# A change to a kernel

A Trainium2 kernel in raw Bass. Each change is traced through the code before it is run; then its result is given, and at the end why.

## The inputs

From the reference program:

~~~python
kernel_name = 'mk_conv_attn_hybrid_d4_conv_nchw128_r2_2c6f0f'
~~~

The reference program's inputs, by name, type and shape:

~~~text
x: float32 [8, 64, 32, 32]
L0_conv_w_theta: float32 [32, 64]
L0_conv_w_phi: float32 [32, 64]
L0_conv_w_g: float32 [32, 64]
L0_conv_w_last: float32 [64, 32]
L1_conv_w_d: float32 [64, 64, 9]
L1_conv_b_d: float32 [64]
L1_conv_w_u: float32 [64, 64, 9]
L1_conv_b_u: float32 [64]
L1_conv_w_r: float32 [64, 64, 9]
L1_conv_b_r: float32 [64]
L1_conv_w_l: float32 [64, 64, 9]
L1_conv_b_l: float32 [64]
L2_attn_Wq: float32 [512, 64]
L2_attn_Wk: float32 [512, 64]
L2_attn_Wv: float32 [512, 64]
L2_attn_Wu: float32 [64, 512]
L2_attn_bu: float32 [64]
L2_ffn_sigma: float32 [16]
L2_ffn_phi: float32 [2048, 16]
L2_ffn_M_u: float32 [4, 3, 64, 64]
L2_ffn_M_phi_plus: float32 [4, 16, 64, 64]
L2_ffn_M_phi_minus: float32 [4, 16, 64, 64]
L2_ffn_log_weights: float32 [4]
L2_ffn_gumbel: float32 [4]
L3_attn_Wq: float32 [64, 64]
L3_attn_bq: float32 [64]
L3_attn_Wk: float32 [64, 64]
L3_attn_bk: float32 [64]
L3_attn_Wv: float32 [64, 64]
L3_attn_bv: float32 [64]
L3_attn_Wo: float32 [64, 64]
L3_attn_bo: float32 [64]
L3_ffn_gate_w: float32 [32, 64]
L3_ffn_gate_b: float32 [32]
L3_ffn_weight1: float32 [32, 65, 256]
L3_ffn_weight2: float32 [32, 257, 64]
~~~

## The kernel

This version passes the check below. Parts that the changes do not touch are left out, as marked.

~~~python
import numpy as np
from contextlib import ExitStack
import concourse.bass as bass
from concourse import mybir
from concourse.alu_op_type import AluOpType as ALU
F32 = mybir.dt.float32
BF16 = mybir.dt.bfloat16
F16 = mybir.dt.float16
ACT = mybir.ActivationFunctionType
AX = mybir.AxisListType
ds = bass.ds
B, C, H, W = 8, 64, 32, 32
T = H * W
P = 2 * C
G = B // 2
HALF = (slice(0, C), slice(C, P))
BANK = 512
TAPS = 9
PAIRS = W // 2
# ... lines 20 to 25 stand in the diff
    def sb(name, shape, dt=F32):
        return ctx.enter_context(nc.sbuf_tensor(name, shape, dt))
    def pb(name, shape, dt=F32):
        return ctx.enter_context(nc.psum_tensor(name, shape, dt))
    def sem(name):
        return nc.alloc_semaphore(name=name)
    return sb, pb, sem
def setup_stage(nc, m, ins):
    WARM = 24
    with ExitStack() as ctx:
        sb, pb, sem = open_pools(nc, ctx)
        w_in, ident_ok, zeroed, const_ok, warm = sem("w_in"), sem("ident_ok"), sem("pads_zeroed"), sem("const_ok"), sem("warmed")
        warm_ps = pb("warm_ps", [P, P])
        with nc.Block() as block:
            def load_x(eng, p):
                for q in range(2):
                    eng.dma_start(m.x[HALF[p], 2 * q:2 * q + 2, :], ins["x"][4 * q + p:4 * q + 4:2].rearrange("g c h w -> c g (h w)")).then_inc(m.x_in[q], 16)
            @block.sync
            def _(sp):
                sp.dma_start(m.w_proj[2 * CB:3 * CB, :], ins["L0_conv_w_g"]).then_inc(w_in, 16)
                sp.dma_start(m.w_last[:, :], ins["L0_conv_w_last"]).then_inc(w_in, 16)
                load_x(sp, 0)
            @block.scalar
            def _(act):
                act.dma_start(m.w_proj[0:CB, :], ins["L0_conv_w_theta"]).then_inc(w_in, 16)
                act.dma_start(m.w_proj[CB:2 * CB, :], ins["L0_conv_w_phi"]).then_inc(w_in, 16)
                load_x(act, 1)
                act.wait_ge(w_in, 64)
            @block.tensor
            def _(pe):
                pe.wait_ge(ident_ok, 1)
                for n in range(WARM):
                    mm = nc.tensor.matmul(warm_ps[:, :], m.ident[:, :], m.ident[:, :], start=True, stop=True)
                mm.then_inc(warm, 1)
            @block.gpsimd
            def _(pool):
                nc.gpsimd.memset(m.ident[:, :], 0.0).then_inc(zeroed, 1)
                nc.gpsimd.memset(m.average[:, :], 0.0).then_inc(zeroed, 1)
                pool.wait_ge(zeroed, 2)
                nc.gpsimd.affine_select(out=m.ident[:, :], in_=m.ident[:, :], compare_op=ALU.not_equal, fill=1.0,
                                        base=0, pattern=[[-1, P]], channel_multiplier=1).then_inc(ident_ok, 1)
                pool.wait_ge(ident_ok, 1)
                for p in range(2):
                    nc.gpsimd.memset(m.average[HALF[p], p * C:(p + 1) * C], 1.0 / C).then_inc(const_ok, 1)
            @block.vector
            def _(dve):
# ... lines 72 to 76 left out
                nc.vector.tensor_tensor(m.centre[:, :], m.ident[:, :], m.average[:, :], ALU.subtract)
                nc.vector.tensor_copy(m.ident_bf[:, :], m.ident[:, :])
CB = C // 2
QUAD = 4
NQ = B // QUAD
def nonlocal_stage(nc, m, extra):
    NB = T // P
# ... lines 84 to 88 left out
    with ExitStack() as ctx:
        sb, pb, sem = open_pools(nc, ctx)
# ... lines 91 to 93 left out
        vt = scratch[:, 2 * NQ * T:2 * NQ * T + NB * B * CB].rearrange("p (k b c) -> p k b c", k=NB, b=B)
# ... lines 95 to 98 left out
        last = sb("nl_last", [P, QUAD, C])
# ... lines 100 to 126 left out
        with nc.Block() as block:
            @block.gpsimd
            def _(pool):
                nc.gpsimd.memset(proj[:, :, :, :], 0.0).then_inc(cleared, 1)
                nc.gpsimd.memset(last[:, :, :], 0.0).then_inc(cleared, 1)
# ... lines 132 to 144 left out
                for par in range(2):
                    for p in range(2):
                        nc.gpsimd.tensor_copy(
                            m.rows[HALF[par], :, p::2, PADP:PADP + PAIRS].rearrange("c h g q -> c g h q"),
# ... lines 149 to 151 left out
            def _(pe):
                for p in range(2):
                    mm = nc.tensor.matmul(ps[2][HALF[p], 0:3 * CB], m.w_proj[:, :], m.ident[0:3 * CB, 0:3 * CB], start=True, stop=True)
                mm.then_inc(wt_ok, 1)
                for im in range(QUAD):
                    mm = nc.tensor.matmul(ps[3][rows_of(im), 0:C], m.w_last[:, :], m.ident[0:C, 0:C], start=True, stop=True)
# ... lines 158 to 178 left out
                def score(s):
                    q, k, pair = s // (2 * NB), s // 2 % NB, s % 2
# ... lines 181 to 189 left out
                    for j, im in enumerate((2 * pair, 2 * pair + 1)):
# ... lines 191 to 200 left out
                def score_t(u):
                    q, c, k = u // (NH * NB), u // NB % NH, u % NB
                    out = [ring[(2 * u + im // 2) % 3][:, (im % 2) * BANK:(im % 2 + 1) * BANK] for im in range(QUAD)]
                    def shifted(pair, start):
                        for im in (2 * pair, 2 * pair + 1):
# ... lines 206 to 242 left out
                def output(w, pair):
                    pe.wait_ge(y_c, w + 1)
                    use_out()
                    for im in (2 * pair, 2 * pair + 1):
                        for par in range(2):
                            mm = nc.tensor.matmul(o_ps[HALF[par], (im % 2) * BANK // 2:(im % 2 + 1) * BANK // 2], last[:, im, :], heads[w % 2][:, par::2],
                                                  start=True, stop=True)
                    mm.then_inc(o_ok, 1)
                def turn_scale(w):
# ... lines 252 to 254 left out
                    for k in range(NB // NH):
                        mm = nc.tensor.matmul(o_ps[:, k * P:(k + 1) * P], wide[:, q, c * NB // NH + k, :, :].rearrange("p i c -> p (i c)"), m.ident[:, :],
# ... lines 257 to 285 left out
            def _(act):
                act.wait_ge(lt_ok, 1)
                act.wait_ge(cleared, 4)
                for im in range(QUAD):
                    nc.scalar.copy(last[rows_of(im), im, :], ps[3][rows_of(im), 0:C]).then_inc(lt_c, 1)
                act.wait_ge(q_ok, 1)
                nc.scalar.copy(theta[0], ps[0][:, :]).then_inc(q_act, 1)
                act.wait_ge(q_act, 1)
                nc.scalar.copy(theta_b[HALF[1], 0, :], theta[0][HALF[0], :]).then_inc(q_act, 1)
                act.wait_ge(q_ok, 3)
                nc.scalar.copy(theta[1], ps[2][:, :]).then_inc(q_act, 1)
                for n in range(ROWS):
                    s, j = n // 2, n % 2
                    q, k, im = n // (NB * QUAD), n // QUAD % NB, n % QUAD
                    if n == 2:
                        act.wait_ge(v_ok, 1)
                        nc.scalar.copy(vt[:, :, 0:QUAD, :].rearrange("p k (g a) c -> p k g (a c)", g=2), ps[2][:, :].rearrange("p (g k c) -> p k g c", g=2, k=NB)).then_inc(v_c, 1)
# ... lines 303 to 307 left out
                for j in range(2 * UNITS):
                    u, pair = j // 2, j % 2
                    act.wait_ge(t_ok, j + 1)
                    if u >= 2 and pair == 0:
                        act.wait_ge(a_ok, u - 1)
                    nc.scalar.activation(probs_t[u % 2][:, 2 * pair:2 * pair + 2, :].rearrange("p a n -> p (a n)"), ring[j % 3][:, :], ACT.Exp).then_inc(p_ok, 1)
            @block.vector
            def _(dve):
# ... lines 316 to 328 left out
                def cut(q):
# ... lines 330 to 332 left out
                    nc.vector.tensor_tensor(rest[:, q, :, :], nmax[:, q, :, :], pieces[:, q, :, :, 0], ALU.subtract).then_inc(cut_step, 1)
# ... lines 334 to 336 left out
                    nc.vector.tensor_tensor(pieces[:, q, :, :, 2], rest[:, q, :, :], pieces[:, q, :, :, 1], ALU.subtract).then_inc(cut_ok, 1)
# ... lines 338 to 343 left out
                for n in range(ROWS):
                    s, j = n // 2, n % 2
                    q, k, im = n // (NB * QUAD), n // QUAD % NB, n % QUAD
                    if n == 2:
                        dve.wait_ge(v_ok, 2)
                        nc.vector.tensor_copy(vt[:, :, QUAD:B, :].rearrange("p k (g a) c -> p k g (a c)", g=2), ps[3][:, :].rearrange("p (g k c) -> p k g c", g=2, k=NB)).then_inc(v_c, 1)
# ... lines 350 to 361 left out
                scale(1)
                uses = 0
                def use_out():
                    nonlocal uses
                    uses += 1
                    dve.wait_ge(o_ok, uses)
                def take_shift(c):
                    use_out()
                    nc.vector.tensor_copy(shift_t[1][:, c * BANK:(c + 1) * BANK], o_ps).then_inc(turn_c, 1)
                    dve.wait_ge(turn_c, c + 2)
                    dve.sem_inc(o_c, 1)
                def take_scale(w):
                    use_out()
                    nc.vector.tensor_copy(scale_t[w % 2][:, :], o_ps).then_inc(o_c, 1)
                def take_heads(w):
                    dve.wait_ge(a_ok, NB * (w + 1))
                    if w >= 2:
                        dve.wait_ge(o_ok, first_out[w - 2] + 1)
                    dve.wait_ge(o_c, scale_use[w])
                    nc.vector.tensor_tensor(heads[w % 2][:, :], y_ps, scale_t[w % 2][:, :], ALU.mult).then_inc(y_c, 1)
                def add(w, pair):
                    q, c = w // NH, w % NH
                    use_out()
                    dst = m.rows[:, c * H // NH:(c + 1) * H // NH, QUAD * q + 2 * pair:QUAD * q + 2 * pair + 2, PADP:PADP + PAIRS]
                    nc.vector.tensor_tensor(dst, o_ps.rearrange("p (b h q) -> p h b q", b=2, h=H // NH), dst, ALU.add).then_inc(o_c, 1)
                dve.wait_ge(placed, 4)
                scale_use, first_out = [], []
                for w in range(GROUPS_Y):
                    if w:
                        first_out.append(uses + 1)
                        add(w - 1, 0)
                        add(w - 1, 1)
                    if w == 0:
                        take_shift(0)
                    take_scale(w)
                    scale_use.append(uses)
                    if w == 0:
                        take_shift(1)
                    take_heads(w)
                add(GROUPS_Y - 1, 0)
                add(GROUPS_Y - 1, 1)
            extra(block)
def conv_passes(nc, m, lines, first, tag, extra, beside=None):
    LINES = H
# ... lines 406 to 418 stand in the diff
            return n if n <= FWD else 2 * FWD - n
        def taps_of(n):
            return first if n <= FWD else first + 1
        with nc.Block() as block:
            @block.tensor
            def _(pe):
                if beside is not None:
                    beside.tensor_first(pe)
                for n in range(1, FWD + BWD + 1):
                    odd = n % 2
# ... lines 429 to 444 stand in the diff
                        beside.tensor(pe, n)
            @block.vector
            def _(dve):
                for k in range(2):
                    nc.vector.memset(high[k][:, :, :], 0.0).then_inc(padded, 1)
                    nc.vector.memset(low[k][:, :, :], 0.0).then_inc(padded, 1)
                dve.wait_ge(padded, 4)
# ... lines 452 to 474 stand in the diff
            def _(act):
# ... lines 476 to 498 stand in the diff
        return self.grid[:, ds(pair * 2 + par, 1), :, PADP:PADP + PAIRS].rearrange("p l b q -> p (l b) q")
    def fetch(self, copy, dst, pair, par):
        return copy(dst, self.at(pair, par))
    refetch = fetch
    def keep(self, copy, line, pair, par):
# ... lines 504 to 509 stand in the diff
        return self.cols[:, ds(pair * 2 + par, 1), :, PADP:PADP + PAIRS].rearrange("p l b q -> p (l b) q")
    def column(self, pair, par, hp):
        return self.rows[HALF[par], hp::2, :, ds(PADP + pair, 1)].rearrange("c r b a -> c b (r a)")
    def token(self, pair, par, hp, p):
        x = self.x[HALF[p], :, :].rearrange("c g (r a w) -> c g r a w", a=2, w=W)
        return x[:, :, :, hp, ds(pair * 2 + par, 1)].rearrange("c g r w -> c g (r w)")
    def fetch(self, copy, dst, pair, par):
        for hp in range(2):
            last = copy(dst[HALF[hp], :, :], self.column(pair, par, hp))
        return last
    def refetch(self, copy, dst, pair, par):
        return copy(dst, self.at(pair, par))
# ... lines 522 to 531 stand in the diff
        def others(block, saved, n):
            weights.stores(block)
            spectral_mixing(nc, m, block, mixing_step, weights)
        conv_passes(nc, m, RowLines(m), 0, "v", others, weights)
def horizontal_passes(nc, m):
    lines = ColumnLines(m)
    def ends(block, saved, n):
        @block.gpsimd
        def _(pool):
            for hp in range(2):
                for p in range(2):
                    src = m.rows[HALF[0], hp::2, p::2, PADP:PADP + 1].rearrange("c r g a -> c g (r a)")
# ... lines 544 to 549 stand in the diff
    TP = BANK // P
    AHEAD = 3
    with ExitStack() as ctx:
        sb, pb, sem = open_pools(nc, ctx)
        square = [sb(f"square{tag}{k}", [P, 2 * TP, C]) for k in range(2)]
        var, dev, inv = (sb(f"{n}{tag}", [P, N, 2 * TP]) for n in ("var", "dev", "inv"))
        scaled = [sb(f"scaled{tag}{k}", [P, 2 * TP, C]) for k in range(2)] if by_token is None else None
        centred = [pb(f"centred{tag}{k}", [P, 2 * TP, C]) for k in range(AHEAD + 1)]
        back = [pb(f"back{tag}{k}", [P, BANK]) for k in range(2)]
        cen_ok, sq_ok, var_ok, dev_ok, inv_ok, scaled_ok, back_ok, out_ok = (sem(n + tag) for n in (
            "centred_ready", "square_ready", "var_ready", "dev_ready", "inv_ready", "scaled_ready", "turned_back", "normed_ready"))
        def scaled_piece(u):
            return scaled[u % 2][:, :, :] if by_token is None else by_token(u)
        with nc.Block() as block:
            @block.tensor
            def _(pe):
                def centre(u):
                    if u > AHEAD:
                        pe.wait_ge(scaled_ok, u - AHEAD)
                    for j in range(TP):
                        mm = nc.tensor.matmul(centred[u % (AHEAD + 1)][:, 2 * j:2 * j + 2, :].rearrange("p a c -> p (a c)"),
                                              m.x_flat[:, u * BANK + j * P:u * BANK + (j + 1) * P], m.centre[:, :], start=True, stop=True)
                    mm.then_inc(cen_ok, 1)
                for u in range(AHEAD):
                    centre(u)
                for u in range(N):
                    if u + AHEAD < N:
                        centre(u + AHEAD)
                    pe.wait_ge(scaled_ok, u + 1)
                    if u >= 2:
                        pe.wait_ge(out_ok, u - 1)
                    for j in range(TP):
                        mm = nc.tensor.transpose(back[u % 2][:, j * P:(j + 1) * P], scaled_piece(u)[:, 2 * j:2 * j + 2, :].rearrange("p a c -> p (a c)"), m.ident[:, :])
                    mm.then_inc(back_ok, 1)
            @block.scalar
            def _(act):
                for u in range(N + AHEAD):
                    if u < N:
                        act.wait_ge(cen_ok, u + 1)
                        if u >= 2:
                            act.wait_ge(var_ok, u - 1)
                        nc.scalar.activation(square[u % 2][:, :, :], centred[u % (AHEAD + 1)][:, :, :], ACT.Square).then_inc(sq_ok, 1)
                    if 1 <= u <= N:
                        act.wait_ge(var_ok, u)
                        nc.scalar.activation(dev[:, u - 1, :], var[:, u - 1, :], ACT.Sqrt, bias=m.eps[:, 0:1], scale=1.0 / C).then_inc(dev_ok, 1)
                    if u >= AHEAD:
                        act.wait_ge(back_ok, u - AHEAD + 1)
                        nc.scalar.copy(out_piece(u - AHEAD), back[(u - AHEAD) % 2][:, :].rearrange("p (c n) -> p c n", n=P)).then_inc(out_ok, 1)
            @block.vector
            def _(dve):
                for u in range(N + 1):
                    if u < N:
                        dve.wait_ge(sq_ok, u + 1)
                        nc.vector.tensor_reduce(var[:, u, :], square[u % 2][:, :, :], axis=AX.X, op=ALU.add).then_inc(var_ok, 1)
                    if u:
# ... lines 605 to 609 left out
                        nc.vector.tensor_tensor(scaled_piece(u - 1), centred[(u - 1) % (AHEAD + 1)][:, :, :],
# ... lines 611 to 660 left out
def window_attention_stage(nc, m, phi_rows):
# ... lines 662 to 666 left out
    with ExitStack() as ctx:
        sb, pb, sem = open_pools(nc, ctx)
        queries = sb("queries", [P, 2, NW, HP, SUB])
        xt = [sb(f"win_xt{k}", [P, 4, P]) for k in range(RING)]
        before = sb("win_before", [WINDOW, P])
# ... lines 672 to 682 left out
        (padded, q_ok, q_act, q_dve, s_ok, cleared, sub_ok, p_ok, pt_ok, pt_act, pt_dve, z_ok, max_ok, sum_ok, inv_ok, n_ok,
         zt_c, o_ok, o_c) = (sem("w_" + n) for n in (
             "padded", "queries", "queries_act", "queries_dve", "scores", "before_cleared", "shifted", "probs", "probs_turned", "pt_act", "pt_dve",
             "heads", "max", "sum", "inv", "normed", "heads_taken", "out", "added"))
# ... lines 687 to 694 left out
        with nc.Block() as block:
# ... lines 696 to 711 left out
            def _(pool):
                nc.gpsimd.memset(before[:, :], 0.0).then_inc(cleared, 1)
                nc.gpsimd.memset(probs[:, :, KEYS:C], 0.0).then_inc(padded, 1)
# ... lines 715 to 722 left out
            def _(pe):
# ... lines 724 to 731 left out
                def scores(i):
# ... lines 733 to 740 left out
                    for p in range(2):
                        for jj in range(2):
                            for high in range(2):
                                for c in range(2):
                                    for r in range(2):
                                        j = 4 * high + 2 * jj + c
                                        mm = nc.tensor.matmul(scored[HALF[c], r, 4 * p + 2 * jj + high, :], queries[HALF[r], p, j, :, :].rearrange("p h n -> p (h n)"),
                                                              image(p, r)[HALF[r], i, j * SUB:j * SUB + KEYS], start=False, stop=True, skip_group_check=True)
                    mm.then_inc(s_ok, 1)
                def turn_probs(i):
# ... lines 751 to 754 left out
                    else:
                        pe.wait_ge(padded, 1)
                    for r in range(2):
                        for p in range(2):
                            for jj in range(2):
                                v = 8 * r + 4 * p + 2 * jj
                                mm = nc.tensor.transpose(t_ps[:, r, p, jj, :], probs[:, v:v + 2, :].rearrange("p a n -> p (a n)"), m.ident[:, :])
# ... lines 762 to 769 left out
                def attend(i):
# ... lines 771 to 775 left out
                    for p in range(2):
                        for t in range(4):
                            for high in range(2):
                                rows = slice(high * C, high * C + KEYS)
                                for r in range(2):
                                    mm = nc.tensor.matmul(z_ps[HALF[r], high, p, t, :, :].rearrange("p h n -> p (h n)"), xt[i % RING][rows, t, p * C:(p + 1) * C],
# ... lines 782 to 832 left out
            def _(dve):
# ... lines 834 to 841 left out
                def shift(i):
# ... lines 843 to 845 left out
                    for r in range(2):
                        some = slice(r * NT // 2, (r + 1) * NT // 2)
                        nc.vector.tensor_tensor(shifted[:, some, :], scored[:, r, :, :], rmax[:, some].to_broadcast([P, NT // 2, KEYS]), ALU.subtract).then_inc(sub_ok, 1)
                def sums(i):
# ... lines 850 to 852 left out
                    nc.vector.tensor_reduce(rsum[:, :], probs[:, :, 0:KEYS], axis=AX.X, op=ALU.add).then_inc(sum_ok, 1)
# ... lines 854 to 858 left out
                def add(i):
                    dve.wait_ge(o_ok, i + 1)
                    x = m.x_flat[:, i * CHUNK:(i + 1) * CHUNK]
                    nc.vector.scalar_tensor_tensor(out=x, in0=o_ps, scalar=m.win_bias[:, 0:1], in1=x, op0=ALU.add, op1=ALU.add).then_inc(o_c, 1)
                def body(i):
                    if loops(i, 1):
                        largest(i + 1)
                    if loops(i, -1):
                        add(i - 1)
# ... lines 868 to 881 left out
                add(LAST)
# ... lines 883 to 903 left out
def spectral_stage(nc, m):
# ... lines 905 to 909 left out
    with ExitStack() as ctx:
        sb, pb, sem = open_pools(nc, ctx)
# ... lines 912 to 922 left out
        (u_ok, apart_ok, ar_set, zero, ut_ok, ut_hi, ut_c, p_ok, p_c, ar_ok, mix_ok, o_c) = (sem("st_" + n) for n in (
            "u", "apart", "taps_stacked", "zeroed", "ut", "ut_high", "ut_taken", "shared", "shared_taken", "ar_done", "mixed", "added"))
# ... lines 925 to 930 left out
        def turned(g, part):
            bank = t_ps[:, :] if g or part == 0 else o_ps[:, part - 1, :, :].rearrange("p b n -> p (b n)")
            n = len(PARTS[part])
            return bank[:, 0:n * SPAN].rearrange("p (i a b c) -> p b i a c", i=n, a=2, b=2)
# ... lines 935 to 943 left out
        with nc.Block() as block:
# ... lines 945 to 955 left out
            def _(pool):
                for g in range(G):
# ... lines 958 to 961 left out
                    nc.gpsimd.tensor_tensor(du[:, ::-1], source[:, 0:SPAN], source[:, SPAN:2 * SPAN], ALU.subtract).then_inc(u_ok, 1)
# ... lines 963 to 979 left out
            def _(pe):
                def turn(g, part):
# ... lines 982 to 984 left out
                    for n, s in enumerate(PARTS[part]):
                        for par in range(2):
                            src = u if s < SPANS else du
                            first = (SPAN * (SPANS - 1 - s) if s < SPANS else 0) + 1 - par
                            mm = nc.tensor.transpose(turned(g, part)[:, :, n, par, :], src[:, first:first + SPAN - 1:2], m.ident[:, :])
                    mm.then_inc(ut_ok, 1)
                def product(out, g, j, b, s, table, lo, first, last):
                    for n, (hu, hf) in enumerate(PRODUCTS):
                        for a in range(2):
                            mm = nc.tensor.matmul(out[HALF[a], :, :], ut[g % 2][:, hu, b, s, a, :],
                                                  table[:, hf, 2 * j:2 * j + 2, lo + 1 - a:lo + 1 - a + SPAN],
                                                  start=first and n == 0, stop=last and n == len(PRODUCTS) - 1, skip_group_check=True)
# ... lines 997 to 1039 left out
                def autoregressive(g):
# ... lines 1041 to 1046 left out
                    for late in range(2):
                        for seg, (lo, cnt) in enumerate(SEGMENTS):
                            for par in range(2):
                                first = (0 if late else AR - 1) + lo + par
                                bank = (lo // (T // 2), par)
                                mm = nc.tensor.matmul(out_of(lo, cnt, par), ar[:, SCALES - 1 - seg, late, :],
                                                      apart[:, :, first:first + cnt - 1:2], start=bank not in opened, stop=False, skip_group_check=True)
                                opened.add(bank)
# ... lines 1055 to 1083 left out
            def _(act):
                def take_high(g, part):
                    act.wait_ge(ut_ok, len(PARTS) * g + part + 1)
                    nc.scalar.copy(tokens(g, 0, part), turned(g, part)).then_inc(ut_hi, 1)
                for later in parts_at(0, -1):
                    take_high(*later)
                for g in range(G):
                    for j in range(KP):
                        for later in parts_at(g, j):
                            take_high(*later)
                        for b in range(2):
# ... lines 1095 to 1097 left out
                            for r in range(2):
                                act.wait_ge(y_ok[r], done + 1)
                                nc.scalar.copy(sums[:, :, b, summed(r)], y_ps[r][:, :, :]).then_inc(y_c[r], 1)
# ... lines 1101 to 1103 left out
                            nc.scalar.copy(shared[done % 2][:, :, :], p_ps[:, :, :]).then_inc(p_c, 1)
            @block.vector
            def _(dve):
                def take_low(g, part):
                    dve.wait_ge(ut_hi, len(PARTS) * g + part + 1)
                    nc.vector.tensor_tensor(tokens(g, 1, part), turned(g, part), tokens(g, 0, part), ALU.subtract).then_inc(ut_c, 1)
                for later in parts_at(0, -1):
                    take_low(*later)
                for g in range(G):
                    for j in range(KP):
                        for later in parts_at(g, j):
                            take_low(*later)
                        for b in range(2):
# ... lines 1117 to 1120 left out
                            for r, op in ((2, ALU.add), (3, ALU.subtract)):
# ... lines 1122 to 1124 left out
                    for b in range(2):
                        for par in range(2):
                            x = m.x[HALF[b], g, par::2].rearrange("c (h n) -> c h n", h=2)
                            last = nc.vector.tensor_tensor(x, o_ps[HALF[par], :, b, :], x, ALU.add)
                    last.then_inc(o_c, 1)
# ... lines 1130 to 1134 left out
def linear_attention_stage(nc, m, ins):
# ... lines 1136 to 1139 left out
    with ExitStack() as ctx:
        sb, pb, sem = open_pools(nc, ctx)
# ... lines 1142 to 1151 left out
        (kv_ok, kv_c, ke_ok, mn_ok, phi_ok, s_ok, s_c, ksum, q_ok, qe_ok, pq_ok, v_ok, d_ok, h_ok, t_ok, t_c, o_ok, o_c, ones_ok) = (
            sem("l_" + n) for n in ("kv", "kv_taken", "key_exp", "key_min", "phi_k", "sums", "sums_masked", "key_sums", "q", "q_exp", "phi_q", "heads",
                                    "den", "normed", "turned", "turned_taken", "out", "added", "ones"))
        def tiles(u):
            return range(u * HT4, (u + 1) * HT4)
        with nc.Block() as block:
# ... lines 1158 to 1161 left out
            def _(pe):
# ... lines 1163 to 1191 left out
                for g in range(G):
# ... lines 1193 to 1203 left out
                    for n, half in enumerate(HALVES):
# ... lines 1205 to 1207 left out
                        for t in range(HT4):
                            mm = nc.tensor.transpose(s_ps[half][:, t * P:(t + 1) * P], heads[:, half * HT4 + t, :], m.ident[:, :])
# ... lines 1210 to 1222 left out
            def _(act):
# ... lines 1224 to 1237 left out
                for g in range(G):
                    if g + 1 < G:
                        exp_queries(g + 1)
                    for n, half in enumerate(HALVES):
# ... lines 1242 to 1244 left out
                        nc.scalar.copy(heads_t[:, half * BANK:(half + 1) * BANK], s_ps[half][:, :]).then_inc(t_c, 1)
# ... lines 1246 to 1248 left out
            def _(dve):
                def take_keys(u):
# ... lines 1251 to 1253 left out
                    nc.vector.tensor_tensor(kv[u % 2][:, :, 0:2 * P], big[u % 2][:, :, :],
                                            m.lin_rows[:, :, :].rearrange("p a (b c) -> p b (a c)", b=1).to_broadcast([P, HT4, 2 * P]), ALU.add).then_inc(kv_c, 1)
                def phi_keys(u):
                    dve.wait_ge(mn_ok, u + 1)
                    nc.vector.scalar_tensor_tensor(out=kv[u % 2][:, :, 0:P], in0=kv[u % 2][:, :, 0:P], scalar=0.0, in1=key_e[u % 2][:, :, :],
                                                   op0=ALU.max, op1=ALU.add).then_inc(phi_ok, 1)
# ... lines 1260 to 1263 left out
                def phi_queries(g):
                    dve.wait_ge(qe_ok, 2 * g + 2)
                    nc.vector.scalar_tensor_tensor(out=q_e[g % 2][:, :], in0=q_e[g % 2][:, :], scalar=1.0, in1=q_r[g % 2][:, :],
                                                   op0=ALU.min, op1=ALU.add).then_inc(pq_ok, 1)
# ... lines 1268 to 1276 left out
                for g in range(G):
                    for n, half in enumerate(HALVES):
                        part = inv[:, half * HT4:(half + 1) * HT4, :]
                        dve.wait_ge(v_ok, 2 * g + n + 1)
                        nc.vector.tensor_scalar(part, big[half][:, :, P:P + NH], m.eps[:, 0:1], None, ALU.add).then_inc(d_ok, 1)
# ... lines 1282 to 1291 left out
                    for n, c in enumerate(HALVES):
                        dve.wait_ge(o_ok, 2 * g + n + 1)
                        x = m.x_flat[:, g * T + c * BANK:g * T + (c + 1) * BANK]
                        nc.vector.scalar_tensor_tensor(out=x, in0=big[0][:, 2 * c:2 * c + 2, :].rearrange("p a c -> p (a c)"), scalar=m.lin_bias[:, 1:2], in1=x,
                                                       op0=ALU.add, op1=ALU.add).then_inc(o_c, 1)
# ... lines 1297 to 1303 left out
QUADS = B // 4
def expert_stage(nc, m, ins, out):
    with ExitStack() as ctx:
        sb, pb, sem = open_pools(nc, ctx)
# ... lines 1308 to 1317 left out
        hidden_t = sb("ex_hidden_t", [P, GROUPS, HT, STRIPS, B])
        made = sb("ex_made", [C, B, EXPERTS])
# ... lines 1320 to 1332 left out
        (g_t, g_c, zeroed, l_ok, x_t, x_c, lg_ok, mx_ok, e_ok, step, keep_ok, k_t, k_c, p_ok, p_c, h_ok, h_c, ht_ok, ht_c, m_ok, m_c, s_t, s_c, o_c, done, b_c) = (
            sem("e_" + n) for n in ("gate_turned", "gate_taken", "zeroed", "logits", "x_turned", "x_taken", "lg", "max", "exp", "step", "kept", "kept_turned",
                                    "kept_taken", "pooled", "pooled_taken", "hidden", "gelu", "hidden_turned", "hidden_taken", "made", "made_taken", "spread_turned", "spread", "added", "stored", "b2"))
        with nc.Block() as block:
            @block.sync
            def _(sp):
# ... lines 1339 to 1342 left out
                sp.wait_ge(done, 16 * B)
# ... lines 1344 to 1351 left out
            def _(pe):
                for p in range(2):
                    mm = nc.tensor.transpose(a_ps[0:C, p * EXPERTS:(p + 1) * EXPERTS], (m.gate, m.ex_b2)[p][:, :], m.ident[0:EXPERTS, 0:EXPERTS])
                mm.then_inc(g_t, 1)
                for n in range(G * 2):
# ... lines 1357 to 1366 left out
                    for t in range(4):
                        mm = nc.tensor.transpose(t_ps[n % 2][:, t * P:(t + 1) * P], m.normed[:, g * 8 + half * 4 + t, :], m.ident[:, :])
                    mm.then_inc(x_t, 1)
                pe.wait_ge(x_c, 2 * G)
                for q in range(QUADS):
                    pe.wait_ge(keep_ok, q + 1)
                    for half in range(2):
                        if q:
                            pe.wait_ge(k_c, half + 1)
                        for t in range(4):
                            tile = half * 4 + t
                            mm = nc.tensor.transpose(t_ps[half][:, t * P:(t + 1) * P], kept[q][:, tile * P:(tile + 1) * P], m.ident[:, :])
# ... lines 1379 to 1384 left out
                pe.wait_ge(p_c, B)
# ... lines 1386 to 1392 left out
                for n in range(GROUPS // 2):
# ... lines 1394 to 1396 left out
                    for k in range(4):
                        mm = nc.tensor.transpose(t_ps[n % 2][:, k * P:(k + 1) * P], hidden[:, 2 * n + k // 2, (k % 2) * P:(k % 2 + 1) * P], m.ident[:, :])
                    mm.then_inc(ht_ok, 1)
                pe.wait_ge(ht_c, GROUPS // 2)
                for e in range(0, EXPERTS, 2):
                    for t in range(HT):
                        for p in range(2):
                            mm = nc.tensor.matmul(b_ps[HALF[p], e // 2 * B:(e // 2 + 1) * B], m.ex_w2[:, e + p, t, :],
# ... lines 1405 to 1407 left out
                for q in range(QUADS):
                    mm = nc.tensor.transpose(a_ps[:, q * C:(q + 1) * C], made[:, 4 * q:4 * q + 4, :].rearrange("c b e -> c (b e)"), m.ident[0:C, 0:C])
                mm.then_inc(s_t, 1)
                pe.wait_ge(s_c, B // 2)
                pe.wait_ge(s_ca, B // 2)
# ... lines 1413 to 1419 left out
            def _(act):
# ... lines 1421 to 1424 left out
                for n in range(2 * G):
# ... lines 1426 to 1429 left out
                    nc.scalar.copy(xt[:, g, half * 4:half * 4 + 4, :], t_ps[n % 2][:, :].rearrange("p (t c) -> p t c", c=P)).then_inc(x_c, 1)
                for q in range(QUADS):
                    for half in range(2):
                        act.wait_ge(k_t, 2 * q + half + 1)
                        nc.scalar.copy(kept_t[q][:, half * 4:half * 4 + 4, :], t_ps[half][:, :].rearrange("p (t c) -> p t c", c=P)).then_inc(k_c, 1)
# ... lines 1435 to 1440 left out
                for b in range(B):
                    if b % 4 >= 2:
                        rows = slice((b % 4) * EXPERTS, (b % 4 + 1) * EXPERTS)
                        nc.scalar.copy(spread[rows, b // 2, (b % 2) * C:(b % 2 + 1) * C], a_ps[rows, (b // 4) * C:(b // 4 + 1) * C]).then_inc(s_ca, 1)
            @block.vector
            def _(dve):
# ... lines 1447 to 1451 left out
                for q in range(QUADS):
# ... lines 1453 to 1455 left out
                    nc.vector.tensor_tensor(stat[:, q, 0:1], stat[:, q, 0:1], m.gate_b[:, 0:1], ALU.subtract).then_inc(lg_ok, 1)
                    dve.wait_ge(lg_ok, 2 * q + 2)
                    nc.vector.tensor_tensor(stat[:, q, 3:4], stat[:, q, 0:1], m.gate_b[:, 0:1], ALU.add).then_inc(mx_ok, 1)
                n = 0
                for q in range(QUADS):
# ... lines 1461 to 1470 left out
                    nc.vector.tensor_tensor(kept[q][:, :], probs[q][:, :], kept[q][:, :], ALU.subtract).then_inc(keep_ok, 1)
# ... lines 1472 to 1477 left out
                for n in range(GROUPS // 2):
                    dve.wait_ge(ht_ok, n + 1)
                    nc.vector.tensor_copy(hidden_t[:, 2 * n:2 * n + 2, :, :, :].rearrange("p q t e b -> p (q t) e b"),
                                          t_ps[n % 2][:, :].rearrange("p (k e b) -> p k e b", k=4, e=STRIPS)[:, :, :, 0:B]).then_inc(ht_c, 1)
                dve.wait_ge(m_ok, 1)
                for p in range(2):
                    nc.vector.tensor_tensor(made[:, :, p::2].rearrange("c b e -> c e b"), b_ps[HALF[p], 0:B * EXPERTS // 2].rearrange("c (e b) -> c e b", b=B),
                                            b2_t[:, p::2].to_broadcast([C, EXPERTS // 2, B]), ALU.add).then_inc(m_c, 1)
                dve.wait_ge(s_t, 1)
                for b in range(B):
# ... lines 1488 to 1490 left out
                for n, (g, c) in enumerate(ORDER):
                    dve.wait_ge(o_ok[g % 2], n // 2 + 1)
                    x = m.x_flat[:, g * T + c * BANK:g * T + (c + 1) * BANK]
                    nc.vector.tensor_tensor(x, out_ps[n % len(out_ps)][:, :], x, ALU.add).then_inc(o_c, 1)
# ... lines 1495 to 1503 left out
def raw_weights(nc, ctx):
    sb, pb, sem = open_pools(nc, ctx)
    raw = RawWeights()
    raw.conv = sb("conv_raw", [P, 2, C * TAPS])
# ... lines 1508 to 1513 left out
def weight_loads(m, raw, ins, sp):
# ... lines 1515 to 1520 left out
    for n, name in enumerate(("d", "u", "r", "l")):
        load(raw.conv[HALF[n // 2], n % 2, :], ins["L1_conv_w_" + name].rearrange("o i k -> o (i k)"))
        for p in range(2):
            load(m.conv_bias[HALF[p], n:n + 1], column("L1_conv_b_" + name))
# ... lines 1525 to 1550 left out
class LateWeights:
    def __init__(self, nc, m, raw, phi_rows, ctx):
        sb, pb, sem = open_pools(nc, ctx)
        self.nc, self.m, self.raw, self.phi_rows = nc, m, raw, phi_rows
        self.padded = sb("conv_padded", [C, 4, TAPS + 2, C])
# ... lines 1556 to 1559 left out
        self.both = sb("phi_both", [FILTERS, NEAR])
# ... lines 1561 to 1573 left out
    def pad_taps(self, n):
        return self.nc.scalar.copy(self.padded[:, n, 1:TAPS + 1, :], self.raw.conv[HALF[n // 2], n % 2, :].rearrange("o (i k) -> o k i", k=TAPS))
    def take_taps(self, n):
        return self.nc.scalar.copy(self.m.taps_hi[:, n, :, :], self.turned[:, :, :, :].rearrange("p s a c -> p s (a c)"))
    def rest_of_taps(self, dve, n):
        dve.wait_ge(self.taken, n + 1)
        self.nc.vector.tensor_tensor(self.m.taps_lo[:, n, :, :], self.turned[:, :, :, :].rearrange("p s a c -> p s (a c)"),
                                     self.m.taps_hi[:, n, :, :], ALU.subtract).then_inc(self.low_taken, 1)
    def turn_taps(self, n, some):
        for s in some:
            for po in range(2):
                first = 2 * s - po + 1
                mm = self.nc.tensor.transpose(self.turned[:, s, po, :], self.padded[:, n, first:first + 2, :].rearrange("o t i -> o (t i)"), self.m.ident[0:C, 0:C])
# ... lines 1587 to 1597 left out
    def tensor(self, pe, n):
        nc, m, raw = self.nc, self.m, self.raw
        if n in (1, 2):
            for k in range(4 * (n - 1), 4 * n):
                mm = nc.tensor.transpose(self.phi_ps[:, k * P:(k + 1) * P], raw.phi[:, k, :], m.ident[:, :])
            if n == 2:
                mm.then_inc(self.phi_ok, 1)
        if n in (3, 4):
            for h in range(4 * (n - 3), 4 * (n - 2)):
                mm = nc.tensor.transpose(self.wut_ps[0:C, h, :], raw.wu[:, h * C:(h + 1) * C], m.ident[0:C, 0:C])
# ... lines 1608 to 1663 left out
    def vector_first(self, dve):
        nc = self.nc
        for edge in (0, TAPS + 1):
            nc.vector.memset(self.padded[:, :, edge, :], 0.0).then_inc(self.edges, 1)
# ... lines 1668 to 1671 left out
    def vector(self, dve, n):
# ... lines 1673 to 1676 left out
        if n == 1:
            nc.vector.tensor_tensor(raw.logits[:, :], raw.logits[:, :], raw.gumbel[:, :], ALU.add).then_inc(self.step, 1)
# ... lines 1679 to 1698 left out
        if n == 8:
            dve.wait_ge(self.row_ok, 2)
            nc.vector.tensor_tensor(self.phi_t[:, 1, SPAN:SPAN + NEAR], self.phi_n[:, 0:NEAR], self.phi_t[:, 0, SPAN:SPAN + NEAR], ALU.subtract).then_inc(self.row_ok, 1)
        if n == 9:
# ... lines 1703 to 1705 left out
            nc.vector.tensor_scalar(self.diag[:, :], m.ident[0:FILTERS, 0:FILTERS], size[:, 3:4], None, ALU.mult).then_inc(self.diag_ok, 1)
# ... lines 1707 to 1734 left out
    def masks(self, pool):
# ... lines 1736 to 1752 left out
        for n in range(NW):
            nc.gpsimd.tensor_copy(m.win_mask[:, n * KEYS:(n + 1) * KEYS], mask[:, :])
            nc.gpsimd.tensor_copy(m.win_rows[:, n * SUB:(n + 1) * SUB], m.ident[0:SUB, 0:SUB])
    def both_parts(self, pool):
        nc, both, phi_t, far = self.nc, self.both, self.phi_t, slice(SPAN + NEAR, PHI_ROW)
        pool.wait_ge(self.pstep, 6)
        nc.gpsimd.tensor_tensor(both[:, :], self.phi_n[:, 0:NEAR], self.phi_n[:, SPAN:T], ALU.add).then_inc(self.both_ok, 1)
# ... lines 1760 to 1762 left out
        nc.gpsimd.tensor_tensor(phi_t[:, 1, far], both[:, :], phi_t[:, 0, far], ALU.subtract).then_inc(self.both_ok, 1)
def spectral_mixing(nc, m, block, step, weights):
    @block.gpsimd
    def _(pool):
# ... lines 1767 to 1776 left out
        link(nc.gpsimd.tensor_scalar(free, pick, -1.0, 1.0, ALU.mult, ALU.add))
# ... lines 1778 to 1780 left out
        link(nc.gpsimd.tensor_tensor(pick, pick, m.soft[:, :], ALU.subtract))
        link(nc.gpsimd.tensor_tensor(shares[:, 0, :], pick, m.soft[:, :], ALU.add))
# ... lines 1783 to 1785 left out
        for i in range(SCALES):
# ... lines 1787 to 1789 left out
            if i:
                link(nc.gpsimd.tensor_tensor(m.ar[:, i, :], m.ar[:, i, :], m.ar[:, i - 1, :], ALU.add))
        pool.wait_ge(m.mats_in, 64)
        for sign, mats in ((0, m.plus), (1, m.minus)):
            for i in range(SCALES):
                by_filter = mats[:, i, :].rearrange("p (k e) -> p k e", e=C)
                link(nc.gpsimd.tensor_tensor(by_filter, by_filter, gains[:, sign, i, :].to_broadcast([P, FILTERS, C]), ALU.mult))
                if i:
                    link(nc.gpsimd.tensor_tensor(mats[:, i, :], mats[:, i, :], mats[:, i - 1, :], ALU.add))
        for i in range(SCALES):
            for par, op in ((0, ALU.add), (1, ALU.subtract)):
# ... lines 1801 to 1817 left out
def hybrid_program(nc, ins, out):
    with ExitStack() as whole:
        sb, pb, sem = open_pools(nc, whole)
# ... lines 1821 to 1823 left out
        m.ident, m.ident_bf = sb("ident", [P, P]), sb("ident_bf", [P, P], BF16)
# ... lines 1825 to 1836 left out
        with nc.cleanup_on_exit(), ExitStack() as ctx:
            sb, pb, sem = open_pools(nc, ctx)
            m.rows, m.cols = sb("rows", [P, H, B, ROWP]), sb("cols", [P, W, B, ROWP])
            m.taps_hi, m.taps_lo = sb("taps_hi", [P, 4, SHIFTS, P], F16), sb("taps_lo", [P, 4, SHIFTS, P], BF16)
            m.conv_bias = sb("conv_bias", [P, 4])
# ... lines 1842 to 1882 left out
def kernel(**inputs):
# ... lines 1884 to 1891 left out
    out = nc.dram_tensor("out_0", (B, C, H, W), F32, kind="ExternalOutput").ap()
# ... lines 1893 to 1895 left out
~~~

## The check

Each version is built for the chip and then run in the instruction-level simulator with its race detector on. The run must end, and the outputs must be finite and agree with the reference within bounds. A version can fail by a data race, a semaphore race, a deadlock, NaN or inf, wrong values, a read of memory that it has not written, or a refusal by the build. The simulator fills memory that was never written with NaN and refuses most reads of bytes that still belong to an earlier tile.

## Change 1, to the kernel above

~~~diff
--- before.py
+++ after.py
@@ -20,6 +20,7 @@
 PADP = 2
 ROWP = PAIRS + 2 * PADP
 SHIFTS = 2 * PADP + 1
+AHEAD = 3
 class Memory:
     pass
 def open_pools(nc, ctx):
@@ -406,13 +407,14 @@
     FWD, BWD = LINES - 1, LINES - 2
     with ExitStack() as ctx:
         sb, pb, sem = open_pools(nc, ctx)
-        conv = [pb(f"conv{tag}{k}", [P, BANK])[:, 0:B * PAIRS].rearrange("p (b q) -> p b q", q=PAIRS) for k in range(2)]
-        running = [sb(f"running{tag}{k}", [P, B, PAIRS]) for k in range(2)]
+        banks = [pb(f"conv{tag}{k}", [P, 2, B, PAIRS]) for k in range(2)]
+        conv = [bank[:, 0, :, :] for bank in banks]
+        running = [bank[:, 1, :, :] for bank in banks] if lines.beside_conv else [sb(f"running{tag}{k}", [P, B, PAIRS])[:, :, :] for k in range(2)]
         high = [sb(f"running_hi{tag}{k}", [P, B, ROWP], F16) for k in range(2)]
         low = [sb(f"running_lo{tag}{k}", [P, B, ROWP], BF16) for k in range(2)]
-        added = [sb(f"added{tag}{k}", [P, B, PAIRS]) for k in range(2)]
-        fetch_ok, line_ok, high_ok, low_ok, conv_ok, saved, padded = (sem(n + tag) for n in (
-            "line_fetched", "line_ready", "line_high", "line_low", "conv_ready", "line_saved", "running_padded"))
+        added = [sb(f"added{tag}{k}", [P, B, PAIRS]) for k in range(AHEAD)]
+        fetch_ok, line_ok, high_ok, low_ok, conv_ok, saved, parted, padded = (sem(n + tag) for n in (
+            "line_fetched", "line_ready", "line_high", "line_low", "conv_ready", "line_saved", "line_part_saved", "running_padded"))
         def inner(tile):
             return tile[:, :, PADP:PADP + PAIRS]
         def line_of(n):
@@ -429,16 +431,21 @@
                     pe.wait_ge(fetch_ok, n)
                     if n > 1:
                         pe.wait_ge(line_ok, n - 1)
-                    nc.tensor.matmul(conv[odd][:, :, :], m.ident[:, :], added[odd][:, :, :], start=True, stop=False)
+                    if lines.beside_conv:
+                        if n > 1:
+                            pe.wait_ge(low_ok, n - 1)
+                        if n > 2:
+                            pe.wait_ge(saved, n - 1)
+                    nc.tensor.matmul(conv[odd], m.ident[:, :], added[n % AHEAD][:, :, :], start=True, stop=False)
                     if beside is not None:
                         beside.taps_ready(pe, n, FWD)
                     pe.wait_ge(high_ok, n)
                     for s in range(SHIFTS):
                         for table in (m.taps_hi, m.taps_lo):
-                            nc.tensor.matmul(conv[odd][:, :, :], table[:, taps_of(n), s, :], high[1 - odd][:, :, s:s + PAIRS], start=False, stop=False)
+                            nc.tensor.matmul(conv[odd], table[:, taps_of(n), s, :], high[1 - odd][:, :, s:s + PAIRS], start=False, stop=False)
                     pe.wait_ge(low_ok, n)
                     for s in range(SHIFTS):
-                        mm = nc.tensor.matmul(conv[odd][:, :, :], m.taps_hi[:, taps_of(n), s, :], low[1 - odd][:, :, s:s + PAIRS],
+                        mm = nc.tensor.matmul(conv[odd], m.taps_hi[:, taps_of(n), s, :], low[1 - odd][:, :, s:s + PAIRS],
                                               start=False, stop=(s == SHIFTS - 1))
                     mm.then_inc(conv_ok, 1)
                     if beside is not None:
@@ -452,23 +459,27 @@
                 def rest(n):
                     dve.wait_ge(line_ok, n + 1)
                     dve.wait_ge(high_ok, n + 1)
-                    nc.vector.tensor_tensor(inner(low[n % 2]), running[n % 2][:, :, :], inner(high[n % 2]), ALU.subtract).then_inc(low_ok, 1)
-                lines.fetch(nc.vector.tensor_copy, running[0][:, :, :], 0, 0).then_inc(line_ok, 1)
+                    nc.vector.tensor_tensor(inner(low[n % 2]), running[n % 2], inner(high[n % 2]), ALU.subtract).then_inc(low_ok, 1)
+                lines.fetch(nc.vector.tensor_copy, running[0], 0, 0).then_inc(line_ok, 1)
                 dve.wait_ge(line_ok, 1)
-                nc.vector.tensor_copy(inner(high[0]), running[0][:, :, :]).then_inc(high_ok, 1)
+                nc.vector.tensor_copy(inner(high[0]), running[0]).then_inc(high_ok, 1)
                 rest(0)
                 if beside is not None:
                     beside.vector_first(dve)
                 for n in range(1, FWD + BWD + 1):
                     odd, wn = n % 2, taps_of(n)
                     dve.wait_ge(conv_ok, n)
-                    nc.vector.scalar_tensor_tensor(out=inner(high[odd]), in0=conv[odd][:, :, :], scalar=m.conv_bias[:, wn:wn + 1],
-                                                   in1=added[odd][:, :, :], op0=ALU.add, op1=ALU.max).then_inc(high_ok, 1)
+                    nc.vector.scalar_tensor_tensor(out=inner(high[odd]), in0=conv[odd], scalar=m.conv_bias[:, wn:wn + 1],
+                                                   in1=added[n % AHEAD][:, :, :], op0=ALU.add, op1=ALU.max).then_inc(high_ok, 1)
                     if n > 1:
                         dve.wait_ge(saved, n - 1)
-                    nc.vector.scalar_tensor_tensor(out=running[odd][:, :, :], in0=conv[odd][:, :, :], scalar=m.conv_bias[:, wn:wn + 1],
-                                                   in1=added[odd][:, :, :], op0=ALU.add, op1=ALU.max).then_inc(line_ok, 1)
+                    if lines.parts and n > FWD + 2:
+                        dve.wait_ge(parted, n - FWD - 2)
+                    nc.vector.scalar_tensor_tensor(out=running[odd], in0=conv[odd], scalar=m.conv_bias[:, wn:wn + 1],
+                                                   in1=added[n % AHEAD][:, :, :], op0=ALU.add, op1=ALU.max).then_inc(line_ok, 1)
                     rest(n)
+                    if lines.parts and n > FWD:
+                        lines.store_part(nc.vector.tensor_copy, running[n % 2], line_of(n) // 2, line_of(n) % 2).then_inc(parted, 1)
                     if beside is not None:
                         beside.vector(dve, n)
             @block.scalar
@@ -476,23 +487,31 @@
                 act.sem_inc(saved, 1)
                 def fetch(n):
                     back, line = n > FWD, line_of(n)
-                    (lines.refetch if back else lines.fetch)(nc.scalar.copy, added[n % 2][:, :, :], line // 2, line % 2).then_inc(fetch_ok, 1)
+                    (lines.refetch if back else lines.fetch)(nc.scalar.copy, added[n % AHEAD][:, :, :], line // 2, line % 2).then_inc(fetch_ok, 1)
                 if beside is not None:
                     beside.scalar_first(act)
-                fetch(1)
-                fetch(2)
+                for n in range(1, AHEAD + 1):
+                    fetch(n)
+                fetched = AHEAD
                 for n in range(1, FWD + BWD + 1):
                     line = line_of(n)
                     act.wait_ge(line_ok, n + 1)
-                    (lines.store if n > FWD else lines.keep)(nc.scalar.copy, running[n % 2][:, :, :], line // 2, line % 2).then_inc(saved, 1)
+                    if lines.beside_conv:
+                        act.wait_ge(low_ok, n + 1)
+                    (lines.store if n > FWD else lines.keep)(nc.scalar.copy, running[n % 2], line // 2, line % 2).then_inc(saved, 1)
                     if n in (FWD - 1, FWD):
                         act.wait_ge(saved, n + 1)
-                    if n + 2 <= FWD + BWD:
-                        fetch(n + 2)
+                    last = n + AHEAD
+                    if FWD - 2 <= n < FWD:
+                        last = n + AHEAD - 1
+                    for k in range(fetched + 1, min(last, FWD + BWD) + 1):
+                        fetch(k)
+                    fetched = max(fetched, last)
                     if beside is not None:
                         beside.scalar(act, n)
             extra(block, saved, FWD + 1)
 class RowLines:
+    parts, beside_conv = False, True
     def __init__(self, m):
         self.grid = m.rows
     def at(self, pair, par):
@@ -504,6 +523,7 @@
         return copy(self.at(pair, par), line)
     store = keep
 class ColumnLines:
+    parts, beside_conv = True, False
     def __init__(self, m):
         self.rows, self.cols, self.x = m.rows, m.cols, m.x
     def at(self, pair, par):
@@ -522,10 +542,11 @@
     def keep(self, copy, line, pair, par):
         return copy(self.at(pair, par), line)
     def store(self, copy, line, pair, par):
-        for hp in range(2):
-            for p in range(2):
-                last = copy(self.token(pair, par, hp, p), line[HALF[hp], p::2, :])
+        for hp, p in ((0, 0), (0, 1), (1, 0)):
+            last = copy(self.token(pair, par, hp, p), line[HALF[hp], p::2, :])
         return last
+    def store_part(self, copy, line, pair, par):
+        return copy(self.token(pair, par, 1, 1), line[HALF[1], 1::2, :])
 def vertical_passes(nc, m, raw, phi_rows, mixing_step):
     with ExitStack() as ctx:
         weights = LateWeights(nc, m, raw, phi_rows, ctx)
@@ -544,6 +565,7 @@
                     nc.gpsimd.tensor_copy(lines.token(0, 0, hp, p), src)
             pool.wait_ge(saved, n)
             lines.store(nc.gpsimd.tensor_copy, lines.at(W // 2 - 1, 1), W // 2 - 1, 1)
+            lines.store_part(nc.gpsimd.tensor_copy, lines.at(W // 2 - 1, 1), W // 2 - 1, 1)
     conv_passes(nc, m, lines, 2, "h", ends)
 def layernorm_stage(nc, m, out_piece, tag, extra=None, by_token=None):
     N = G * T // BANK
~~~

### Trace

1. The hunks, in order.
   - Constant `AHEAD = 3` at module level.
   - `conv_passes`: `banks`, two PSUM tensors `[P, 2, B, PAIRS]`. `conv` is half 0. `running` is half 1 when `lines.beside_conv`, else SBUF. `added` grows from 2 to `AHEAD` slots. A new semaphore `parted`.
   - TensorE: two extra waits, on `low_ok` and `saved`; the operands are `conv[odd]` and `added[n % AHEAD]`.
   - VectorE: new operand forms, a wait on `parted`, and `store_part` after `rest(n)`.
   - ScalarE: three fetches ahead, a wait on `low_ok`, a new refetch schedule.
   - `RowLines` has `beside_conv` True; `ColumnLines` has `parts` True. `store` makes three copies and `store_part` the fourth.
   - GpSimd `ends` calls `store_part` too.

2. Operands. `B * PAIRS` is 128, so a tensor is 256 fp32, 1 KiB, and a conv output is 512 B inside one bank. In the vertical pass VectorE and ScalarE now read and write PSUM. All these writes are fp32, which the Trainium skill's PSUM page allows. `rest` reads `running` from PSUM and `inner(high[...])` from SBUF, so one PSUM tensor input. The `scalar_tensor_tensor` reads conv from PSUM and `added` from SBUF. GpSimd's horizontal work reads `lines.at(...)`, which is `cols` in SBUF, so it gets no PSUM operand.

3. Counts. `line_ok` is 1 after the first line and k+1 after running line k; `low_ok` is k+1 after `rest(k)`. `saved` starts with `act.sem_inc(saved, 1)` and is k+1 after ScalarE stores line k.

4. Can TensorE write conv half 0 while another engine uses half 1 of that tensor? At n=1 it writes tensor 1, while the initial line sits in tensor 0. At n=2, `pe.wait_ge(low_ok, 1)` means `rest(0)` has read `running[0]`; ScalarE never stores line 0. At n=3, `low_ok >= 2` is `rest(1)` and `saved >= 2` is the store of line 1, the last readers of `running[1]`. At n=61 the values 60 and 60 cover line 59. From n=3 on, the high copy of line n-2 precedes running line n-2, covered by `line_ok >= n-1`; that of line 0 precedes `rest(0)`, covered by `low_ok >= 1`. The same-tensor collision is closed.

5. Does ScalarE collide with VectorE there? ScalarE waits `low_ok >= n+1`, after `rest(n)`. VectorE next touches that tensor at n+2, behind `conv_ok n+2`, whose matmuls waited for `saved >= n+1`, the store of line n. In between VectorE uses the other tensor. These waits order both directions.

6. Do the two tensors fall in separate banks? Formerly each was `[P, BANK]`, a full 2 KiB; now each is 1 KiB. TensorE at n waits only for `line_ok n-1`, so its identity matmul may run while VectorE reads conv n-1 from the other tensor. If the two shared a bank, that would collide in both passes. The lines that show allocator placement are not printed. One printed hint is `take_taps`: it copies the whole of `turned` into `taps_hi[:, n, :, :]`, so `turned` has 5 × 2 × 64 = 640 columns, 2560 B. Unless that is a slice of a rounded allocation, byte packing would put its tail in a bank with whatever follows, while ScalarE reads it beside TensorE work; this favours placement by whole banks. The explicit old `[P, BANK]` points the other way. This stays a risk without a printed proof.

7. Accumulation bits. Each conv group starts with `start=True` and ends before the next group on the in-order TensorE. That clears bits and no data, so `running` in half 1 keeps its values. No matmul targets half 1, so VectorE's indifference to the bits does no harm.

8. `added` slots. `fetch(1..3)` fill slots 1, 2, 0. At n=1 ScalarE waits `line_ok >= 2`, then `fetch(4)` overwrites slot 1. Its readers were the identity matmul of n=1 (complete by `conv_ok 1`) and two VectorE ops, the second of which raised `line_ok`. The slot is free.

9. Turn-around, FWD=31, BWD=30. n=28 gives last=31, so `fetch(31)` reads line 31. n=29 gives last 31 and fetches nothing. n=30 waits `saved >= 31`, then `fetch(32)` reads line 30, stored at n=30, into slot 2, last used by n=29. n=31 waits `saved >= 32`, then `fetch(33)` and `fetch(34)` read lines 29 and 28, into slots 0 and 1, used by 30 and 31, both finished at `line_ok >= 32`. n=32 has last=35, line 27. n=58 has last=61, line 1; after that `min` stops it. All 61 fetches occur once and in order, so `fetch_ok n` means line n.

10. In-place rows. Does the backward store of line 30 (n=32) overwrite before its fetch reads? `line_ok 33` depends on conv 32, which waited `fetch_ok 32`. The read comes first.

11. Horizontal `running` in SBUF. VectorE rewrites slot n%2 after `saved >= n-1`, the store of n-2, and `parted >= n-33` for n > 33. `parted` is k-31 after line k, so n=34 asks 1, the part of line 32. The value matches. `store_part` reads `running[n % 2]` after `rest(n)`, which waited `line_ok n+1`.

12. Token coverage. `store` covers (0,0), (0,1), (1,0) and `store_part` covers (1,1): four disjoint token sets. Lines 30 to 1 go through ScalarE and VectorE. GpSimd writes line 31, by both calls after `saved >= 32`, and line 0 from `rows`. Destinations in `m.x` are disjoint by column or by `hp`/`p`. No token is lost or doubly written.

13. Deadlock. TensorE n needs `saved n-1` and `low_ok n-1`, both from line n-2, which needs `conv_ok n-2`. ScalarE's `low_ok n+1` needs `rest(n)`, which waits only on VectorE's own counts. VectorE's `saved n-1` needs line n-2. Every printed edge points to an earlier line. Hooks such as `beside.scalar` are largely left out, but storing n-2 precedes `beside.scalar(act, n-2)`, so the new TensorE wait reaches back no later than before that hook.

14. Weighing. Ordering, slots, counts, coverage and operands close on printed lines. The riskiest new access is TensorE writing half 0 beside `running`, closed by `pe.wait_ge(low_ok, n - 1)` and `pe.wait_ge(saved, n - 1)`. The remaining doubt is whether two 1 KiB tensors share a bank, which would show as a data race. The forecast is a pass with that reservation.

Verdict before the run: it passes the check (chance of passing: 66 in 100).

### Result

The version passed the check. It also gave the right result on a Trainium2 chip.

## Why change 1 passed

A near version failed with a data race:

~~~text
PsumBankConflict: PSUM bank conflict (core 0): DVE READ(convv1) and the earlier Activation READ(convv1) both use PSUM bank 7, partitions 0-31, and nothing orders them: the earlier instruction is Activation instruction #146 and engine DVE is only synchronized with Activation instructions through #143.
Prior Instruction I-3463 : ACT TensorCopy wait:S[line_readyv]>=2 out=[dt.float32@rows_set+162:[[5120, 128], [20, 8], [1, 16]]] in=[dt.float32@convv1_set+128:[[256, 128], [1, 128]]]  update:S[line_savedv]++1
[cut]
~~~

From that version to this one:

~~~diff
--- before.py
+++ after.py
@@ -409,5 +409,6 @@
         sb, pb, sem = open_pools(nc, ctx)
         banks = [pb(f"conv{tag}{k}", [P, 2, B, PAIRS]) for k in range(2)]
-        conv, running = [bank[:, 0, :, :] for bank in banks], [bank[:, 1, :, :] for bank in banks]
+        conv = [bank[:, 0, :, :] for bank in banks]
+        running = [bank[:, 1, :, :] for bank in banks] if lines.beside_conv else [sb(f"running{tag}{k}", [P, B, PAIRS])[:, :, :] for k in range(2)]
         high = [sb(f"running_hi{tag}{k}", [P, B, ROWP], F16) for k in range(2)]
         low = [sb(f"running_lo{tag}{k}", [P, B, ROWP], BF16) for k in range(2)]
@@ -431,4 +432,9 @@
                     if n > 1:
                         pe.wait_ge(line_ok, n - 1)
+                    if lines.beside_conv:
+                        if n > 1:
+                            pe.wait_ge(low_ok, n - 1)
+                        if n > 2:
+                            pe.wait_ge(saved, n - 1)
                     nc.tensor.matmul(conv[odd], m.ident[:, :], added[n % AHEAD][:, :, :], start=True, stop=False)
                     if beside is not None:
@@ -491,4 +497,6 @@
                     line = line_of(n)
                     act.wait_ge(line_ok, n + 1)
+                    if lines.beside_conv:
+                        act.wait_ge(low_ok, n + 1)
                     (lines.store if n > FWD else lines.keep)(nc.scalar.copy, running[n % 2], line // 2, line % 2).then_inc(saved, 1)
                     if n in (FWD - 1, FWD):
@@ -504,5 +512,5 @@
             extra(block, saved, FWD + 1)
 class RowLines:
-    parts = False
+    parts, beside_conv = False, True
     def __init__(self, m):
         self.grid = m.rows
@@ -516,5 +524,5 @@
     store = keep
 class ColumnLines:
-    parts = True
+    parts, beside_conv = True, False
     def __init__(self, m):
         self.rows, self.cols, self.x = m.rows, m.cols, m.x
@@ -558,4 +566,5 @@
             pool.wait_ge(saved, n)
             lines.store(nc.gpsimd.tensor_copy, lines.at(W // 2 - 1, 1), W // 2 - 1, 1)
+            lines.store_part(nc.gpsimd.tensor_copy, lines.at(W // 2 - 1, 1), W // 2 - 1, 1)
     conv_passes(nc, m, lines, 2, "h", ends)
 def layernorm_stage(nc, m, out_piece, tag, extra=None, by_token=None):
~~~

The riskiest point is ScalarE's store of a line from `running[n % 2]`, which in the vertical pass now shares a PSUM bank with `conv` of the same parity. VectorE's `rest(n)` reads the same half and was released by the same count, `line_ok >= n + 1`. Two reads lose no data in program terms, but the Trainium skill's PSUM page says that two engines on one bank and quadrant collide, reads against reads included.

`act.wait_ge(low_ok, n + 1)` under `beside_conv` puts the store after `rest(n)`. On the other side, TensorE's `pe.wait_ge(saved, n - 1)` puts the store of line n-2 before matmul n. `conv_ok` n then carries that order to VectorE's next reads of the tensor.

The near version lacked these waits. Its message names an Activation copy of `convv1_set+128`, half 1, that waits only `line_readyv` >= 2, the store at n=1, against a VectorE read of `convv1`, with nothing ordering them in bank 7. The VectorE instruction is not identified. Likely it is `rest(1)`. The n=3 `scalar_tensor_tensor` into `high`, issued before `dve.wait_ge(saved, n - 1)`, had no printed wait that ordered it there either. The `low_ok` wait closes the first and the `saved` wait the second.

The trace in hindsight. Step 5 decided it: it closes the pair that the near message points to, and step 4 closes TensorE's side.

Step 2 is false in "VectorE and ScalarE now read and write PSUM": ScalarE's printed accesses in the pass only read it, since `keep` and `store` write `rows` and `fetch` writes `added`.

Step 13 is false in "Every printed edge points to an earlier line": VectorE's `conv_ok` n and ScalarE's `low_ok` n+1 concern line n itself. These edges run one way, so no cycle follows.

Step 6 is false in "TensorE at n waits only for `line_ok n-1`": it also waits for `fetch_ok` n and, in the vertical pass, for `low_ok` n-1 and `saved` n-1. None of these concerns VectorE's reads of conv n-1, so its conclusion stands. For the rest, step 6 rested on allocator lines left out and guessed from `turned`. The pass settles its doubt for the simulator: in a shared bank, the identity matmul of n would be unordered with VectorE's reads of conv n-1.

To carry over. When a buffer moves from SBUF into a PSUM bank, check each pair of engines on that bank, two readers released by the same count included, for a wait that orders them both ways.
